# A change to a kernel

A Trainium2 kernel in Tile for eight cores. Each change is traced through the code before it is run; then its result is given, and at the end why.

## The inputs

From the reference program:

~~~python
kernel_name = 'mk_adj_preln_d4_adj_r2_be734c'
~~~

The reference program's inputs, by name, type and shape, before any split over the cores:

~~~text
x: bfloat16 [64, 128, 128]
adj: bfloat16 [64, 128, 128]
nodemask: bfloat16 [64, 128]
L0_gnn_W: bfloat16 [128, 128]
L0_gnn_a: bfloat16 [4, 64]
L1_gnn_eps: bfloat16 [1]
L1_gnn_W1: bfloat16 [128, 256]
L1_gnn_b1: bfloat16 [256]
L1_gnn_W2: bfloat16 [256, 128]
L1_gnn_b2: bfloat16 [128]
L2_gnn_weight: bfloat16 [128, 128]
L2_gnn_bias: bfloat16 [128]
L3_gnn_weight: bfloat16 [5, 128, 128]
L3_gnn_w_ih: bfloat16 [384, 128]
L3_gnn_w_hh: bfloat16 [384, 128]
L3_gnn_b_ih: bfloat16 [384]
L3_gnn_b_hh: bfloat16 [384]
~~~

## The kernel

This version passes the check below.

~~~python
import concourse.bass as bass
from concourse import mybir
from concourse.libnrt import PhysicalAddress, get_dma_mask_from_physical, logical_to_physical_core_id
F32 = mybir.dt.float32
BF16 = mybir.dt.bfloat16
ACTF = mybir.ActivationFunctionType
ALU = mybir.AluOpType
AX = mybir.AxisListType
ET = mybir.EngineType
P = 128
GPC = 8
NG = 4
G = GPC // NG
C = G * P
H = 4
DH = 32
LAYERS = 5
MASKC = -5.0 * 2.0 ** 53
def input_shard_spec():
    ax = ("core_a", "core_b", "hbm")
    return {
        "x": (ax, None, None),
        "adj": (ax, None, None),
        "nodemask": (ax, None),
    }
HOP = 170.0
HOPS = {("PE", "DVE"): 196.0, ("PE", "ACT"): 197.0, ("ACT", "PE"): 174.0, ("DVE", "PE"): 154.0,
        ("DVE", "POOL"): 155.0, ("DVE", "ACT"): 128.0, ("POOL", "DVE"): 70.0, ("ACT", "POOL"): 180.0,
        ("ACT", "DVE"): 152.0, ("POOL", "ACT"): 130.0, ("POOL", "PE"): 110.0,
        ("DVE", "DVE"): 90.0, ("PE", "PE"): 0.0, ("ACT", "ACT"): 60.0, ("POOL", "POOL"): 60.0}
class Op:
    __slots__ = ("choices", "fn", "deps", "users", "prio", "grp", "end", "eng", "left", "name", "at", "idx", "table", "bank", "war")
    def __init__(self, choices, fn, deps, grp, name, idx):
        self.choices = choices
        self.fn = fn
        self.deps = deps
        self.users = []
        self.grp = grp
        self.name = name
        self.end = None
        self.eng = None
        self.prio = 0.0
        self.left = len(deps)
        self.at = 0.0
        self.idx = idx
        self.table = None
class Plan:
    def __init__(self):
        self.ops = []
        self.writer = {}
        self.readers = {}
        self.alias = {}
    def add(self, choices, fn, r=(), w=(), grp=0, name="", table=None, bank=None):
        deps = {}
        for k in r:
            for o in self.writer.get(k, ()):
                deps[o.idx] = o
        for k in w:
            for o in self.writer.get(k, ()):
                deps[o.idx] = o
            for o in self.readers.get(k, ()):
                deps[o.idx] = o
        op = Op(choices, fn, list(deps.values()), grp, name or "/".join(w), len(self.ops))
        op.table = table
        op.bank = bank
        op.war = []
        if bank is not None:
            op.war = [o for o in op.deps if o in self.writer.get(bank.key, ()) or o in self.readers.get(bank.key, ())]
        for d in op.deps:
            d.users.append(op)
        for k in w:
            self.writer[k] = [op]
            self.readers[k] = []
        for k in r:
            self.readers.setdefault(k, []).append(op)
        self.ops.append(op)
        return op
    def schedule(self, bias, slack, weight, phase=1760.0):
        tick = 3413.3
        for op in reversed(self.ops):
            c = min((v / 2.0 if e == "PE" else v) for e, v in op.choices.items())
            op.prio = c + max((u.prio + HOP for u in op.users), default=0.0)
            if op.grp == NG:
                op.prio = -1e9
        for op in self.ops:
            op.left = len(op.deps)
        ready = [o for o in self.ops if not o.left]
        free = {"PE": 400.0, "ACT": 2300.0, "DVE": 400.0, "POOL": 2000.0}
        cols = {}
        fills = [o for o in self.ops if o.bank is not None]
        for o in self.ops:
            o.end = None
        def pe_rate(t):
            k = int((t - phase) // tick)
            if cols.get(k - 1, 0.0) < 3060.0:
                return 1.2
            return 2.4 if cols.get(k - 2, 0.0) < 3060.0 else 1.95
        table = "exp"
        done = []
        while ready:
            cand = []
            for op in ready:
                best = None
                for e, c in op.choices.items():
                    st = free.get(e, 0.0)
                    for d in op.deps:
                        st = max(st, d.end + HOPS.get((d.eng, e), 0.0))
                    if e == "PE":
                        c = c / pe_rate(st)
                    elif e == "ACT" and op.table not in (None, table):
                        c = c + 1283.0
                    cost = st + c * (1.0 + weight.get(e, 0.0))
                    if best is None or cost < best[3]:
                        best = (e, st, c, cost)
                cand.append((best[1], op, best[0], best[2]))
            m = min(c[0] for c in cand)
            while True:
                t = free["PE"]
                k = int((t - phase) // tick)
                d = 128.0 / pe_rate(t) + 3.0
                if t + d > m or cols.get(k, 0.0) > FILL:
                    break
                x = next((o for o in fills if o.end is None and all(
                    w.end is not None and w.end + 250.0 <= t for w in o.war)), None)
                if x is None:
                    break
                f = Op({"PE": 128.0}, x.bank.fill, [], 0, "fill", len(self.ops) + len(done))
                f.eng, f.at, f.end = "PE", t, t + d
                free["PE"] = t + d
                cols[k] = cols.get(k, 0.0) + 128.0
                done.append(f)
            st, op, e, c = max((c for c in cand if c[0] <= m + slack),
                               key=lambda c: c[1].prio + bias[c[1].grp])
            op.eng = e
            op.at = st
            op.end = st + c
            free[e] = op.end
            if e == "ACT" and op.table:
                table = op.table
            if e == "PE":
                k = int((st - phase) // tick)
                cols[k] = cols.get(k, 0.0) + op.choices["PE"]
            done.append(op)
            ready.remove(op)
            for u in op.users:
                u.left -= 1
                if not u.left:
                    ready.append(u)
        done.sort(key=lambda o: (o.at, o.idx))
        self.cols = cols
        return done
def pe(n, k=1):
    return {"PE": float(k * max(60, n + 5))}
def act(n, ptr=0):
    return 50.0 + 0.837 * n + 93.0 * ptr
def dve(n, ptr=0):
    return 66.0 + 1.04 * n + 60.0 * ptr
def kernel(tc, ins, outs):
    nc = tc.nc
    from contextlib import ExitStack
    pl = Plan()
    V, S, T, GP = nc.vector, nc.scalar, nc.tensor, nc.gpsimd
    with ExitStack() as es:
        const = es.enter_context(tc.tile_pool(name="const", bufs=1))
        psum = es.enter_context(tc.tile_pool(name="psum", bufs=1, space=bass.MemoryType.PSUM))
        def sb(shape, dtype, name):
            return const.tile(shape, dtype, name=name, tag=name)
        class Bank:
            def __init__(self, b, shape, dtype):
                self.b = b
                self.key = f"bank{b}"
                self.shape = shape
                self.dtype = dtype
                self.t = None
            def fill(self, e):
                t = self.ap()
                flat = t[:] if len(self.shape) == 2 else t[:].rearrange(
                    ("p a b -> p (a b)", "p a b c -> p (a b c)", "p a b c d -> p (a b c d)")[len(self.shape) - 3])
                T.matmul(flat[:, 0:P], lhsT=onesb[:], rhs=onesb[:], start=True, stop=True, skip_group_check=True)
            def ap(self):
                if self.t is None:
                    self.t = psum.tile(self.shape, self.dtype, tag=f"pb{self.b}", name=f"pb{self.b}")
                return self.t
        def grp_sb(shape, dtype, name):
            return [sb(shape, dtype, f"{name}{i}") for i in range(NG)]
        x_bf = grp_sb([P, G, P], BF16, "x_bf")
        adj_bf = grp_sb([P, G, P], BF16, "adj_bf")
        W_sb = sb([P, P], BF16, "W_sb")
        acol = sb([P, 2], BF16, "acol")
        rows = sb([16, P], BF16, "rows")
        W1_sb = sb([P, 2 * P], BF16, "W1_sb")
        W2_sb = sb([P, 2, P], BF16, "W2_sb")
        eps_sb = sb([P, 1], BF16, "eps_sb")
        b2_sb = sb([P, P], BF16, "b2_sb")
        bias_sb = sb([P, P], BF16, "bias_sb")
        w2_sb = sb([P, P], BF16, "w2_sb")
        Wl_sb = sb([P, LAYERS, P], BF16, "Wl_sb")
        wih_sb = sb([P, 3, P], BF16, "wih_sb")
        whh_sb = sb([P, 3, P], BF16, "whh_sb")
        ident = sb([P, P], BF16, "ident")
        onesb = sb([P, P], BF16, "onesb")
        hm1 = sb([P, H], BF16, "hm1")
        hmask = sb([P, H], BF16, "hmask")
        mhalf = sb([P, G], F32, "mhalf")
        sel = sb([P, H * G, P], BF16, "sel")
        WT = sb([P, P], BF16, "WT")
        amT = sb([P, 3, H], BF16, "amT")
        wa = sb([P, 3, H], BF16, "wa")
        identq = sb([P, P], BF16, "identq")
        cols = sb([P, 16], F32, "cols")
        brz = sb([P, 2], F32, "brz")
        wihT = sb([P, 3, P], BF16, "wihT")
        whhT = sb([P, 3, P], BF16, "whhT")
        ieps = sb([P, P], BF16, "ieps")
        eps1 = sb([P, 1], F32, "eps1")
        warm = sb([P, 1], F32, "warm")
        nMT = grp_sb([P, P], BF16, "nMT")
        mask1 = grp_sb([P, G, P], BF16, "mask1_")
        maskT = grp_sb([P, G, P], BF16, "maskT")
        adjT = grp_sb([P, G, P], BF16, "adjT")
        adjTe = grp_sb([P, G, P], BF16, "adjTe")
        A01 = grp_sb([P, G, P], BF16, "A01_")
        stats = grp_sb([P, G, 6], F32, "stats")
        mv = grp_sb([P, G, 2], F32, "mv")
        ve = grp_sb([P, G], F32, "ve")
        rstd = grp_sb([P, G], F32, "rstd")
        nmr = grp_sb([P, G], F32, "nmr")
        hln = grp_sb([P, G, P], BF16, "hln")
        h0T = grp_sb([P, G, P], BF16, "h0T")
        hpx = grp_sb([P, G, H, DH + 1], BF16, "hpx")
        ei = grp_sb([P, H, G], F32, "ei")
        Rm = grp_sb([P, H, G], F32, "Rm")
        u_ = grp_sb([P, H, G], F32, "u")
        Mx = grp_sb([P, P], BF16, "Mx")
        E = grp_sb([P, H, G, P], BF16, "E")
        rs = grp_sb([P, G, H], F32, "rs")
        tmp = grp_sb([P, G, H, DH], F32, "tmp")
        x1 = grp_sb([P, G, P], F32, "x1_")
        x2 = grp_sb([P, G, P], F32, "x2_")
        x3 = grp_sb([P, G, P], F32, "x3_")
        hhT = grp_sb([P, G, P], BF16, "hhT")
        z1 = grp_sb([P, 2, G, P], BF16, "z1_")
        pT = grp_sb([P, G, P], BF16, "pT")
        hs = [grp_sb([P, G, P], BF16, f"hs{k}_") for k in range(2)]
        m_ = grp_sb([P, G, P], BF16, "m")
        ag = grp_sb([P, G, P], BF16, "ag")
        r_ = grp_sb([P, G, P], BF16, "r")
        z_ = grp_sb([P, G, P], BF16, "z")
        t_ = grp_sb([P, G, P], BF16, "t")
        zh = grp_sb([P, G, P], BF16, "zh")
        zc = grp_sb([P, G, P], BF16, "zc")
        n_ = grp_sb([P, G, P], BF16, "n")
        y_ = grp_sb([P, G, P], BF16, "y")
        x_in = ins["x"].rearrange("g n d -> n g d")
        adj_in = ins["adj"].rearrange("g n d -> n g d")
        nc.vector.memset(onesb[:], 1.0)
        nc.gpsimd.affine_select(out=ident[:], in_=onesb[:], pattern=[[-1, P]],
                                compare_op=ALU.is_equal, fill=0.0, base=0, channel_multiplier=1)
        nc.gpsimd.affine_select(out=hm1[:], in_=onesb[:, 0:H], pattern=[[-DH, H]],
                                compare_op=ALU.is_ge, fill=0.0, base=0, channel_multiplier=1)
        nc.gpsimd.affine_select(out=hmask[:], in_=hm1[:], pattern=[[DH, H]],
                                compare_op=ALU.is_ge, fill=0.0, base=DH - 1, channel_multiplier=-1)
        nc.gpsimd.memset(mhalf[:], -0.5)
        nc.gpsimd.memset(b2_sb[:], 0.0)
        nc.gpsimd.memset(bias_sb[:], 0.0)
        nc.sync.dma_start(out=x_bf[0][:], in_=x_in[:, 0:G, :])
        nc.scalar.dma_start(out=W_sb[:], in_=ins["L0_gnn_W"][:, :])
        nc.sync.dma_start(out=adj_bf[0][:], in_=adj_in[:, 0:G, :])
        for t in range(2):
            nc.sync.dma_start(out=acol[:, t:t + 1], in_=ins["L0_gnn_a"][:, t * DH:(t + 1) * DH])
        for i in range(1, NG):
            nc.sync.dma_start(out=x_bf[i][:], in_=x_in[:, i * G:(i + 1) * G, :])
            nc.sync.dma_start(out=adj_bf[i][:], in_=adj_in[:, i * G:(i + 1) * G, :])
        nc.sync.dma_start(out=eps_sb[:], in_=ins["L1_gnn_eps"].rearrange("(a b) -> a b", a=1).partition_broadcast(P).rearrange("p a b -> p (a b)"))
        nc.sync.dma_start(out=W1_sb[:], in_=ins["L1_gnn_W1"][:, :])
        nc.sync.dma_start(out=W2_sb[:], in_=ins["L1_gnn_W2"].rearrange("(k p) d -> p k d", p=P))
        nc.sync.dma_start(out=rows[0:2, :], in_=ins["L1_gnn_b1"].rearrange("(k p) -> k p", p=P))
        nc.sync.dma_start(out=rows[2:5, :], in_=ins["L3_gnn_b_ih"].rearrange("(k p) -> k p", p=P))
        nc.sync.dma_start(out=rows[5:8, :], in_=ins["L3_gnn_b_hh"].rearrange("(k p) -> k p", p=P))
        nc.sync.dma_start(out=rows[8:16, :], in_=ins["nodemask"][:, :])
        nc.sync.dma_start(out=b2_sb[0:1, :], in_=ins["L1_gnn_b2"].rearrange("(a b) -> a b", a=1))
        nc.sync.dma_start(out=bias_sb[0:1, :], in_=ins["L2_gnn_bias"].rearrange("(a b) -> a b", a=1))
        nc.sync.dma_start(out=w2_sb[:], in_=ins["L2_gnn_weight"][:, :])
        nc.sync.dma_start(out=Wl_sb[:], in_=ins["L3_gnn_weight"].rearrange("l d e -> d l e"))
        nc.sync.dma_start(out=wih_sb[:], in_=ins["L3_gnn_w_ih"].rearrange("(k p) d -> p k d", p=P))
        nc.sync.dma_start(out=whh_sb[:], in_=ins["L3_gnn_w_hh"].rearrange("(k p) d -> p k d", p=P))
        def ld(name, ns):
            pl.add({"LD" + name: ns}, None, w=(name,))
        for i in range(NG):
            ld(f"x{i}", 2480.0 if i == 0 else 4650.0 + 750.0 * (i - 1))
            ld(f"adj{i}", 3200.0 if i == 0 else 5030.0 + 750.0 * (i - 1))
        ld("W", 2950.0)
        ld("acol", 4300.0)
        ld("ident", 1900.0)
        ld("hmask", 2300.0)
        for k, nm in enumerate(("eps", "W1", "W2", "rows", "b2", "bias", "w2", "Wl", "wih", "whh")):
            ld(nm, 7000.0 + 500.0 * k)
        def cp(e, out, in_):
            if e == "ACT":
                S.activation(out=out, in_=in_, func=ACTF.Copy)
            elif e == "DVE":
                V.tensor_copy(out=out, in_=in_)
            else:
                GP.tensor_copy(out=out, in_=in_)
        def relu(e, out, in_):
            if e == "ACT":
                S.activation(out=out, in_=in_, func=ACTF.Relu)
            else:
                V.tensor_scalar(out=out, in0=in_, scalar1=0.0, scalar2=None, op0=ALU.max)
        A = pl.add
        def prep_gat():
            b = Bank(6, [P, P], BF16)
            A(pe(P), lambda e: T.transpose(b.ap()[:], W_sb[:], ident[:]), r=("W", "ident"), w=(b.key,))
            A({"DVE": 132.0}, lambda e: V.tensor_copy(out=WT[:], in_=b.ap()[:]), r=(b.key,), w=("WT",))
            def am(e):
                for t in range(2):
                    V.tensor_tensor(out=amT[:, t, :], in0=hmask[:], in1=acol[:, t:t + 1].to_broadcast([P, H]),
                                    op=ALU.mult)
                V.tensor_scalar(out=amT[:, 2, :], in0=amT[:, 1, :], scalar1=0.25, scalar2=None, op0=ALU.mult)
            A({"DVE": 350.0}, am, r=("acol", "hmask"), w=("amT",))
            b2 = Bank(7, [P, 3 * H], F32)
            A(pe(64), lambda e: T.matmul(b2.ap()[:], lhsT=WT[:], rhs=amT[:].rearrange("p t h -> p (t h)"),
                                         start=True, stop=True), r=("WT", "amT"), w=(b2.key,))
            A({"DVE": 80.0}, lambda e: V.tensor_copy(out=wa[:].rearrange("p t h -> p (t h)"), in_=b2.ap()[:]),
              r=(b2.key,), w=("wa0", "wa1", "waq"))
            A({"DVE": 102.0}, lambda e: V.tensor_scalar(
                out=identq[:], in0=ident[:], scalar1=0.25, scalar2=None, op0=ALU.mult), r=("ident",), w=("identq",))
            A({"POOL": 980.0}, lambda e: GP.tensor_copy(
                out=sel[:], in_=ident[:, 0:H * G].unsqueeze(2).to_broadcast([P, H * G, P])), r=("ident",), w=("sel",))
            for i in range(NG):
                A({"POOL": 140.0}, lambda e, i=i: GP.memset(Mx[i][:], 0.0), w=(f"Mx{i}",))
                A({"POOL": 40.0}, lambda e, i=i: GP.memset(hpx[i][:, :, :, DH:DH + 1], 1.0), w=(f"hpo{i}",))
        def prep_late():
            b = Bank(6, [P, 16], BF16)
            A(pe(16), lambda e: T.transpose(b.ap()[:], rows[:], ident[0:16, 0:16]), r=("rows", "ident"), w=(b.key,))
            A({"DVE": 82.0}, lambda e: V.tensor_copy(out=cols[:], in_=b.ap()[:]), r=(b.key,), w=("cols",))
            A({"DVE": 72.0}, lambda e: V.tensor_tensor(out=brz[:], in0=cols[:, 2:4], in1=cols[:, 5:7], op=ALU.add),
              r=("cols",), w=("brz",))
            for k, (src, dst) in enumerate(((wih_sb, wihT), (whh_sb, whhT))):
                nm = ("wih", "whh")[k]
                gb = Bank(6 + k, [P, 3, P], BF16)
                def tr(e, src=src, gb=gb):
                    for j in range(3):
                        T.transpose(gb.ap()[:, j, :], src[:, j, :], ident[:])
                A(pe(P, 3), tr, r=(nm, "ident"), w=(gb.key,))
                A({"DVE": 266.0, "ACT": 372.0}, lambda e, dst=dst, gb=gb: cp(e, dst[:], gb.ap()[:]),
                  r=(gb.key,), w=(nm + "T",))
        def adj_forms(i):
            A({"DVE": 135.0, "POOL": 1020.0}, lambda e: (GP if e == "POOL" else V).tensor_scalar(
                out=mask1[i][:], in0=adj_bf[i][:], scalar1=0.0, scalar2=MASKC, op0=ALU.is_le, op1=ALU.mult),
              r=(f"adj{i}",), w=(f"mask{i}",), grp=i)
            b = Bank(2 * i + 1, [P, G, P], BF16)
            def tr(e):
                for g in range(G):
                    T.transpose(b.ap()[:, g, :], adj_bf[i][:, g, :], ident[:])
            A(pe(P, G), tr, r=(f"adj{i}", "ident"), w=(b.key,), grp=i)
            A({"DVE": 198.0, "ACT": 264.0}, lambda e: cp(e, adjT[i][:], b.ap()[:]), r=(b.key,), w=(f"adjT{i}",), grp=i)
            A({"DVE": 135.0, "POOL": 1020.0}, lambda e: (GP if e == "POOL" else V).tensor_scalar(
                out=maskT[i][:], in0=adjT[i][:], scalar1=0.0, scalar2=0.25 * MASKC, op0=ALU.is_le, op1=ALU.mult),
              r=(f"adjT{i}",), w=(f"maskT{i}",), grp=i)
        def adj_forms_late(i):
            if i == 0:
                A({"DVE": 70.0}, lambda e: V.tensor_scalar(
                    out=eps1[:], in0=eps_sb[:], scalar1=1.0, scalar2=None, op0=ALU.add), r=("eps",), w=("eps1",))
                A({"DVE": 163.0}, lambda e: V.tensor_scalar(
                    out=ieps[:], in0=ident[:], scalar1=eps1[:], scalar2=None, op0=ALU.mult),
                  r=("ident", "eps1"), w=("ieps",))
            A({"POOL": 623.0, "DVE": 202.0},
              lambda e: (GP if e == "POOL" else V).tensor_tensor(
                  out=adjTe[i][:], in0=adjT[i][:], in1=ieps[:].unsqueeze(1).to_broadcast([P, G, P]), op=ALU.add),
              r=(f"adjT{i}", "ieps"), w=(f"adjTe{i}",), grp=i)
            A({"DVE": 135.0, "POOL": 1020.0},
              lambda e: (GP if e == "POOL" else V).tensor_scalar(
                  out=A01[i][:], in0=adj_bf[i][:], scalar1=0.0, scalar2=0.0, op0=ALU.is_equal, op1=ALU.is_equal),
              r=(f"adj{i}",), w=(f"A01{i}",), grp=i)
        def ln(i, x, xk, relu_in_apply):
            def bn(e):
                for g in range(G):
                    V.bn_stats(out=stats[i][:, g, :], in_=x[:, g, :])
                for g in range(G):
                    V.bn_aggr(out=mv[i][:, g, :], in_=stats[i][:, g, :])
                V.tensor_scalar(out=ve[i][:], in0=mv[i][:, :, 1], scalar1=1e-5, scalar2=None, op0=ALU.add)
            A({"DVE": 800.0}, bn, r=(xk,), w=(f"mv{i}",), grp=i)
            A({"POOL": 664.0}, lambda e: GP.tensor_tensor(out=rstd[i][:], in0=ve[i][:], in1=mhalf[:], op=ALU.pow),
              r=(f"mv{i}",), w=(f"rstd{i}",), grp=i)
            def nm(e):
                V.scalar_tensor_tensor(out=nmr[i][:], in0=mv[i][:, :, 0], scalar=-1.0, in1=rstd[i][:],
                                       op0=ALU.mult, op1=ALU.mult)
            def app(e):
                if e == "ACT":
                    for g in range(G):
                        S.activation(out=hln[i][:, g, :], in_=x[:, g, :],
                                     func=ACTF.Relu if relu_in_apply else ACTF.Identity,
                                     bias=nmr[i][:, g:g + 1], scale=rstd[i][:, g:g + 1])
                else:
                    for g in range(G):
                        V.tensor_scalar(out=hln[i][:, g, :], in0=x[:, g, :], scalar1=mv[i][:, g, 0:1],
                                        scalar2=rstd[i][:, g:g + 1], op0=ALU.subtract, op1=ALU.mult)
                    if relu_in_apply:
                        V.tensor_scalar(out=hln[i][:], in0=hln[i][:], scalar1=0.0, scalar2=None, op0=ALU.max)
            if relu_in_apply:
                A({"DVE": 80.0}, nm, r=(f"mv{i}", f"rstd{i}"), w=(f"nmr{i}",), grp=i)
                A({"ACT": G * 387.0, "DVE": 640.0}, app, r=(f"mv{i}", f"rstd{i}", f"nmr{i}", xk), w=(f"hln{i}",), grp=i)
            else:
                A({"DVE": G * 250.0}, app, r=(f"mv{i}", f"rstd{i}", xk), w=(f"hln{i}",), grp=i)
        def transpose_relu(i, bno, dst, dk):
            b = Bank(bno, [P, G, P], BF16)
            def tr(e):
                for g in range(G):
                    T.transpose(b.ap()[:, g, :], hln[i][:, g, :], ident[:])
            A(pe(P, G), tr, r=(f"hln{i}", "ident"), w=(b.key,), grp=i)
            A({"DVE": 198.0, "ACT": 264.0}, lambda e: relu(e, dst[:], b.ap()[:]), r=(b.key,), w=(dk,), grp=i)
        def gat(i):
            b0, b1 = 2 * i, 2 * i + 1
            ln(i, x_bf[i], f"x{i}", False)
            transpose_relu(i, b0, h0T[i], f"h0T{i}")
            hk = f"h0T{i}"
            hb = Bank(b1, [P, 2, G, H, DH], F32)
            def hp(e):
                first = True
                for g in range(G):
                    T.matmul(hb.ap()[:, 0, g].rearrange("p h d -> p (h d)"), lhsT=h0T[i][:, g, :], rhs=W_sb[:],
                             start=(g == 0), stop=False, skip_group_check=True)
                for g in range(G):
                    T.matmul(hb.ap()[:, 1, g, :, 0], lhsT=h0T[i][:, g, :], rhs=wa[:, 0, :], start=False,
                             stop=(g == G - 1), skip_group_check=True)
            A({"PE": 380.0}, hp, r=(hk, "W", "wa0"), w=(hb.key,), grp=i)
            A({"DVE": 75.0}, lambda e: V.tensor_copy(
                out=ei[i][:], in_=hb.ap()[:, 1, :, :, 0].rearrange("p g h -> p h g")),
              r=(hb.key,), w=(f"ei{i}",), grp=i)
            A({"ACT": 264.0, "DVE": 332.0}, lambda e: cp(e, hpx[i][:, :, :, 0:DH], hb.ap()[:, 0]),
              r=(hb.key,), w=(f"hpx{i}",), grp=i)
            for h2 in range(2):
                rb = Bank((b0, b1)[h2], [P, 2, G, P], F32)
                def rr(e, rb=rb, h2=h2):
                    for k in range(2):
                        T.matmul(rb.ap()[:, k], lhsT=ident[:], rhs=mask1[i][:], start=(k == 0), stop=False,
                                 skip_group_check=True)
                    for k in range(2):
                        T.matmul(rb.ap()[:, k], lhsT=wa[:, 1, h2 * 2 + k:h2 * 2 + k + 1].to_broadcast([P, P]), rhs=h0T[i][:], start=False, stop=(k == 1),
                                 skip_group_check=True)
                A(pe(C, 4), rr, r=(hk, f"mask{i}", "wa1"), w=(rb.key,), grp=i)
                A({"DVE": 598.0}, lambda e, rb=rb, h2=h2: V.tensor_reduce(
                    out=Rm[i][:, h2 * 2:h2 * 2 + 2, :], in_=rb.ap()[:], axis=AX.X, op=ALU.max),
                  r=(rb.key,), w=(f"Rm{i}{h2}",), grp=i)
            def mx(e):
                V.tensor_tensor(out=u_[i][:], in0=ei[i][:], in1=Rm[i][:], op=ALU.add)
                V.tensor_scalar(out=u_[i][:], in0=u_[i][:], scalar1=0.0, scalar2=None, op0=ALU.max)
                V.scalar_tensor_tensor(out=Mx[i][:, 0:H * G], in0=Rm[i][:].rearrange("p h g -> p (h g)"), scalar=-0.25, in1=u_[i][:].rearrange("p h g -> p (h g)"),
                                       op0=ALU.mult, op1=ALU.subtract)
            A({"DVE": 480.0}, mx, r=(f"Rm{i}0", f"Rm{i}1", f"ei{i}"), w=(f"Mx{i}",), grp=i)
            zbs = [Bank(b0, [P, 2, G, P], F32), Bank(b1, [P, 2, G, P], F32)]
            def zz(e, h2):
                zb = zbs[h2].ap()
                for k in range(2):
                    T.matmul(zb[:, k], lhsT=wa[:, 0, h2 * 2 + k:h2 * 2 + k + 1].to_broadcast([P, P]), rhs=h0T[i][:], start=(k == 0), stop=False,
                             skip_group_check=True)
                for g in range(G):
                    T.matmul(zb[:, :, g, :], lhsT=h0T[i][:, g, :], rhs=wa[:, 1, h2 * 2:h2 * 2 + 2].unsqueeze(2).to_broadcast([P, 2, P]), start=False,
                             stop=(g == G - 1), skip_group_check=True)
            A(pe(C, 4), lambda e: zz(e, 0), r=(hk, "wa0", "wa1"), w=(zbs[0].key,), grp=i)
            A({"DVE": 602.0}, lambda e: V.scalar_tensor_tensor(
                out=zbs[0].ap()[:], in0=zbs[0].ap()[:], scalar=0.0,
                in1=maskT[i][:].unsqueeze(1).to_broadcast([P, 2, G, P]), op0=ALU.max, op1=ALU.add),
              r=(f"maskT{i}",), w=(zbs[0].key,), grp=i)
            mb = Bank(b1, [P, P], BF16)
            A(pe(P), lambda e: T.transpose(mb.ap()[:], Mx[i][:], ident[:]),
              r=(f"Mx{i}", "ident"), w=(mb.key,), grp=i)
            A({"DVE": 132.0}, lambda e: V.tensor_copy(out=nMT[i][:], in_=mb.ap()[:]),
              r=(mb.key,), w=(f"nMT{i}",), grp=i)
            A(pe(C, 4), lambda e: zz(e, 1), r=(hk, "wa0", "wa1"), w=(zbs[1].key,), grp=i)
            A({"ACT": 478.0}, lambda e: S.activation(out=zbs[1].ap()[:], in_=zbs[1].ap()[:], func=ACTF.Relu),
              w=(zbs[1].key,), grp=i)
            for h2 in range(2):
                def lin(e, h2=h2):
                    zb = zbs[h2].ap()
                    for g in range(G):
                        T.matmul(zb[:, :, g, :], lhsT=h0T[i][:, g, :], rhs=wa[:, 2, h2 * 2:h2 * 2 + 2].unsqueeze(2).to_broadcast([P, 2, P]), start=False,
                                 stop=False, skip_group_check=True)
                        if h2 == 1:
                            T.matmul(zb[:, :, g, :], lhsT=mask1[i][:, g, :],
                                     rhs=identq[:].unsqueeze(1).to_broadcast([P, 2, P]), start=False, stop=False,
                                     skip_group_check=True)
                    for g in range(G):
                        for k in range(2):
                            T.matmul(zb[:, k, g, :], lhsT=sel[:, (h2 * 2 + k) * G + g, :], rhs=nMT[i][:], start=False,
                                     stop=(g == G - 1 and k == 1), skip_group_check=True)
                A(pe(C, 4 + 2 * h2), lin, r=(hk, f"mask{i}", "waq", "identq", "sel", f"nMT{i}"),
                  w=(zbs[h2].key,), grp=i)
                A({"ACT": 478.0}, lambda e, h2=h2: S.activation(
                    out=E[i][:, h2 * 2:h2 * 2 + 2], in_=zbs[h2].ap()[:], func=ACTF.Exp, scale=0.8),
                  r=(zbs[h2].key,), w=(f"E{i}{h2}",), grp=i, table="exp")
            ob = Bank(b0, [P, G, H, DH + 1], F32)
            def av(e, h2):
                for k in range(2):
                    for g in range(G):
                        hd = 2 * h2 + k
                        T.matmul(ob.ap()[:, g, hd, :], lhsT=E[i][:, hd, g, :], rhs=hpx[i][:, g, hd, :],
                                 start=True, stop=True)
            A({"PE": 250.0}, lambda e: av(e, 0), r=(f"E{i}0", f"hpx{i}", f"hpo{i}"), w=(ob.key,), grp=i)
            A({"PE": 250.0}, lambda e: av(e, 1), r=(f"E{i}1", f"hpx{i}", f"hpo{i}"), w=(ob.key,), grp=i)
            def o1(e):
                V.reciprocal(out=rs[i][:], in_=ob.ap()[:, :, :, DH])
                V.tensor_tensor(out=tmp[i][:], in0=ob.ap()[:, :, :, 0:DH],
                                in1=rs[i][:].unsqueeze(3).to_broadcast([P, G, H, DH]), op=ALU.mult)
            A({"DVE": 580.0}, o1, r=(ob.key,), w=(f"tmp{i}",), grp=i)
            A({"DVE": 335.0, "POOL": 610.0}, lambda e: (GP if e == "POOL" else V).tensor_tensor(
                out=x1[i][:], in0=tmp[i][:].rearrange("p g h d -> p g (h d)"), in1=x_bf[i][:], op=ALU.add),
              r=(f"tmp{i}", f"x{i}"), w=(f"x1{i}",), grp=i)
        def gin(i):
            b0, b1 = 2 * i, 2 * i + 1
            ln(i, x1[i], f"x1{i}", True)
            b = Bank(b1, [P, G, P], F32)
            def agg(e):
                for g in range(G):
                    T.matmul(b.ap()[:, g, :], lhsT=hln[i][:, g, :], rhs=adjTe[i][:, g, :], start=True, stop=True)
            A(pe(P, G), agg, r=(f"hln{i}", f"adjTe{i}"), w=(b.key,), grp=i, bank=b)
            A({"ACT": 264.0, "DVE": 332.0}, lambda e: cp(e, hhT[i][:], b.ap()[:]), r=(b.key,), w=(f"hhT{i}",), grp=i)
            zp = Bank(b0, [P, 2, G, P], F32)
            def w1(e):
                for k in range(2):
                    T.matmul(zp.ap()[:, k], lhsT=W1_sb[:, k * P:(k + 1) * P], rhs=hhT[i][:], start=(k == 0),
                             stop=(k == 1), skip_group_check=True)
            A(pe(C, 2), w1, r=(f"hhT{i}", "W1"), w=(zp.key,), grp=i, bank=zp)
            for k in range(2):
                def rl(e, k=k):
                    if e == "ACT":
                        S.activation(out=z1[i][:, k], in_=zp.ap()[:, k], func=ACTF.Relu, bias=cols[:, k:k + 1])
                    else:
                        V.tensor_scalar(out=z1[i][:, k], in0=zp.ap()[:, k], scalar1=cols[:, k:k + 1], scalar2=0.0,
                                        op0=ALU.add, op1=ALU.max)
                A({"ACT": 358.0, "DVE": 394.0}, rl, r=(zp.key, "cols"), w=(f"z1{i}{k}",), grp=i)
            ob = Bank(b1, [P, G, P], F32)
            def w2(e):
                T.matmul(ob.ap()[:], lhsT=onesb[:], rhs=b2_sb[:].unsqueeze(1).to_broadcast([P, G, P]),
                         start=True, stop=False)
                for k in range(2):
                    for g in range(G):
                        T.matmul(ob.ap()[:, g, :], lhsT=z1[i][:, k, g, :], rhs=W2_sb[:, k, :], start=False,
                                 stop=(g == G - 1 and k == 1))
            A(pe(P, 6), w2, r=(f"z1{i}0", f"z1{i}1", "b2", "W2"), w=(ob.key,), grp=i, bank=ob)
            A({"DVE": 335.0}, lambda e: V.tensor_tensor(out=x2[i][:], in0=ob.ap()[:], in1=x1[i][:], op=ALU.add),
              r=(ob.key, f"x1{i}"), w=(f"x2{i}",), grp=i)
        def gcn(i):
            b0, b1 = 2 * i, 2 * i + 1
            ln(i, x2[i], f"x2{i}", True)
            b = Bank(b0, [P, G, P], F32)
            def agg(e):
                for g in range(G):
                    T.matmul(b.ap()[:, g, :], lhsT=hln[i][:, g, :], rhs=adjT[i][:, g, :], start=True, stop=True)
            A(pe(P, G), agg, r=(f"hln{i}", f"adjT{i}"), w=(b.key,), grp=i, bank=b)
            A({"ACT": 264.0, "DVE": 332.0}, lambda e: cp(e, pT[i][:], b.ap()[:]), r=(b.key,), w=(f"pT{i}",), grp=i)
            ob = Bank(b1, [P, G, P], F32)
            def w2(e):
                T.matmul(ob.ap()[:], lhsT=onesb[:], rhs=bias_sb[:].unsqueeze(1).to_broadcast([P, G, P]),
                         start=True, stop=False)
                for g in range(G):
                    T.matmul(ob.ap()[:, g, :], lhsT=pT[i][:, g, :], rhs=w2_sb[:], start=False, stop=(g == G - 1))
            A(pe(P, 4), w2, r=(f"pT{i}", "bias", "w2"), w=(ob.key,), grp=i, bank=ob)
            A({"DVE": 335.0}, lambda e: V.tensor_tensor(out=x3[i][:], in0=ob.ap()[:], in1=x2[i][:], op=ALU.add),
              r=(ob.key, f"x2{i}"), w=(f"x3{i}",), grp=i)
        def gru_layer(i, l):
            hT, hk = hs[(l + 1) % 2][i], f"hs{(l + 1) % 2}{i}"
            b0, b1 = 2 * i, 2 * i + 1
            bb = Bank(b1, [P, 2, G, P], F32)
            def mm(e):
                for g in range(G):
                    T.matmul(bb.ap()[:, 0, g, :], lhsT=hT[:, g, :], rhs=Wl_sb[:, l, :], start=(g == 0), stop=False,
                             skip_group_check=True)
            A(pe(P, G), mm, r=(hk, "Wl"), w=(bb.key,), grp=i, bank=bb)
            A({"ACT": 264.0, "DVE": 332.0}, lambda e: cp(e, m_[i][:], bb.ap()[:, 0]), r=(bb.key,), w=(f"m{i}",), grp=i)
            ba = Bank(b0, [P, 2, G, P], F32)
            def hh(e):
                for k in range(2):
                    T.matmul(ba.ap()[:, k], lhsT=whhT[:, k, :], rhs=hT[:], start=(k == 0), stop=False,
                             skip_group_check=True)
            A(pe(C, 2), hh, r=(hk, "whhT"), w=(ba.key,), grp=i, bank=ba)
            def agg(e):
                for g in range(G):
                    T.matmul(bb.ap()[:, 1, g, :], lhsT=m_[i][:, g, :], rhs=A01[i][:, g, :], start=False,
                             stop=(g == G - 1), skip_group_check=True)
            A(pe(P, G), agg, r=(f"m{i}", f"A01{i}"), w=(bb.key,), grp=i)
            A({"ACT": 264.0, "DVE": 332.0}, lambda e: cp(e, ag[i][:], bb.ap()[:, 1]), r=(bb.key,), w=(f"ag{i}",), grp=i)
            def ih(e):
                for k in range(2):
                    T.matmul(ba.ap()[:, k], lhsT=wihT[:, k, :], rhs=ag[i][:], start=False, stop=(k == 1),
                             skip_group_check=True)
            A(pe(C, 2), ih, r=(f"ag{i}", "wihT"), w=(ba.key,), grp=i)
            A({"ACT": 358.0}, lambda e: S.activation(out=r_[i][:], in_=ba.ap()[:, 0], func=ACTF.Sigmoid, bias=brz[:, 0:1]),
              r=(ba.key, "brz"), w=(f"r{i}",), grp=i, table="sig")
            bc = Bank(b1, [P, 2, G, P], F32)
            def hn(e):
                T.matmul(bc.ap()[:, 0], lhsT=whhT[:, 2, :], rhs=hT[:], start=True, stop=False, skip_group_check=True)
                T.matmul(bc.ap()[:, 1], lhsT=wihT[:, 2, :], rhs=ag[i][:], start=False, stop=False,
                         skip_group_check=True)
            A(pe(C, 2), hn, r=(hk, "whhT", f"ag{i}", "wihT"), w=(bc.key,), grp=i)
            A({"DVE": 394.0}, lambda e: V.scalar_tensor_tensor(
                out=t_[i][:], in0=bc.ap()[:, 0], scalar=cols[:, 7:8], in1=r_[i][:], op0=ALU.add, op1=ALU.mult),
              r=(bc.key, f"r{i}", "cols"), w=(f"t{i}",), grp=i)
            A({"ACT": 358.0}, lambda e: S.activation(out=z_[i][:], in_=ba.ap()[:, 1], func=ACTF.Sigmoid, bias=brz[:, 1:2]),
              r=(ba.key, "brz"), w=(f"z{i}",), grp=i, table="sig")
            A({"POOL": 625.0, "DVE": 202.0}, lambda e: (GP if e == "POOL" else V).tensor_tensor(
                out=zh[i][:], in0=z_[i][:], in1=hT[:], op=ALU.mult), r=(f"z{i}", hk), w=(f"zh{i}",), grp=i)
            A({"POOL": 363.0, "DVE": 135.0}, lambda e: (GP if e == "POOL" else V).tensor_scalar(
                out=zc[i][:], in0=z_[i][:], scalar1=-1.0, scalar2=1.0, op0=ALU.mult, op1=ALU.add),
              r=(f"z{i}",), w=(f"zc{i}",), grp=i)
            A(pe(C), lambda e: T.matmul(bc.ap()[:, 1], lhsT=ident[:], rhs=t_[i][:], start=False, stop=True,
                                        skip_group_check=True), r=(f"t{i}",), w=(bc.key,), grp=i)
            A({"ACT": 358.0}, lambda e: S.activation(out=n_[i][:], in_=bc.ap()[:, 1], func=ACTF.Tanh, bias=cols[:, 4:5]),
              r=(bc.key, "cols"), w=(f"n{i}",), grp=i)
            A({"DVE": 202.0}, lambda e: V.tensor_tensor(out=n_[i][:], in0=n_[i][:], in1=zc[i][:], op=ALU.mult),
              r=(f"zc{i}",), w=(f"n{i}",), grp=i)
            ho = hs[l % 2][i]
            A({"DVE": 202.0}, lambda e: V.tensor_tensor(out=ho[:], in0=n_[i][:], in1=zh[i][:], op=ALU.add),
              r=(f"n{i}", f"zh{i}"), w=(f"hs{l % 2}{i}",), grp=i)
        def finish(i):
            hT, hk = hs[(LAYERS + 1) % 2][i], f"hs{(LAYERS + 1) % 2}{i}"
            ob = Bank(2 * i, [P, G, P], F32)
            def tr(e):
                for g in range(G):
                    T.matmul(ob.ap()[:, g, :], lhsT=hT[:, g, :], rhs=ident[:], start=True, stop=True)
            A(pe(P, G), tr, r=(hk,), w=(ob.key,), grp=i)
            def fin(e):
                for g in range(G):
                    V.scalar_tensor_tensor(out=y_[i][:, g, :], in0=ob.ap()[:, g, :],
                                           scalar=cols[:, 8 + i * G + g:9 + i * G + g], in1=x3[i][:, g, :],
                                           op0=ALU.mult, op1=ALU.add)
            A({"DVE": 520.0}, fin, r=(ob.key, "cols", f"x3{i}"), w=(f"y{i}",), grp=i)
        wb = Bank(4, [P, G, P], F32)
        for k in range(NWARM):
            A(pe(2 * P - 5), lambda e: T.matmul(
                wb.ap()[:], lhsT=onesb[:], rhs=onesb[:].unsqueeze(1).to_broadcast([P, G, P]),
                start=True, stop=True), w=(wb.key,), grp=NG)
        prep_gat()
        for i in range(NG):
            adj_forms(i)
        prep_late()
        for i in range(NG):
            gat(i)
            adj_forms_late(i)
        for i in range(NG):
            gin(i)
        for i in range(NG):
            gcn(i)
        for i in range(NG):
            ln(i, x3[i], f"x3{i}", False)
            transpose_relu(i, 2 * i, hs[1][i], f"hs1{i}")
        for l in range(LAYERS):
            for i in range(NG):
                gru_layer(i, l)
        for i in range(NG):
            finish(i)
        order = pl.schedule(BIAS, SLACK, WEIGHT)
        gath = [nc.dram_tensor(f"gath{i}", [8, G, P, P], BF16) for i in range(NG)]
        out = outs[0].rearrange("(r i g) n d -> i r g n d", r=8, i=NG)
        with tc.collective(replica_groups=[list(range(8))], shared_outs=[t[:] for t in gath], sems=NG) as cc:
            def send(i):
                for arm in tc.SwitchCoreId([ET.Pool, ET.SP], n=512):
                    rank = arm.logical % 8
                    base = arm.logical - rank
                    root = logical_to_physical_core_id(base, arm.node_id_4, trn_type="TRN2")
                    total = 0
                    for r in range(1, 8):
                        src = logical_to_physical_core_id(base + r, arm.node_id_4, trn_type="TRN2")
                        mask = get_dma_mask_from_physical(src, root)
                        total += bin(mask).count("1")
                        if r == rank:
                            pa = PhysicalAddress.from_phys(root)
                            cc.remote_dma(gath[i][rank].rearrange("g n d -> n g d"), y_[i][:],
                                          remote_sem=cc.sems[i], pid=pa.pnc, routing_id=pa.rid,
                                          dma_engine_mask=mask)
                    if rank == 0:
                        cc.wait_entry_barrier(synchronizes=[gath[i][:]])
                        nc.sync.dma_start(out=out[i][0].rearrange("g n d -> n g d"), in_=y_[i][:])
                        cc.wait_inc(cc.sems[i], total, acquire=[gath[i][:]])
                        nc.sync.dma_start(out=out[i][1:8], in_=gath[i][1:8])
            with tc.manual_schedule(engines={ET.PE, ET.Activation, ET.DVE, ET.Pool}):
                nc.scalar.activation(out=warm[:], in_=onesb[:, 0:1], func=ACTF.Exp)
                for op in order:
                    if op.fn is not None:
                        op.fn(op.eng)
                    if op.name[0] == "y":
                        send(op.grp)
BIAS = [9000.0, 6000.0, 3000.0, 0.0, 0.0]
SLACK = 40.0
WEIGHT = {"DVE": 0.6, "ACT": 0.3}
NWARM = 20
FILL = 3800.0
~~~

## The check

Each version is built for the chip and then run in the instruction-level simulator with its race detector on. The run must end, and the outputs must be finite and agree with the reference within bounds. A version can fail by a data race, a semaphore race, a deadlock, NaN or inf, wrong values, a read of memory that it has not written, or a refusal by the build. The simulator fills memory that was never written with NaN and refuses most reads of bytes that still belong to an earlier tile. Tile gives a tile its slot at its first write; tiles of one tag take their slots in the order in which the code first writes them, while other ready work may be reordered; a deadlock over slots is found when the kernel is built. The race detector takes semaphore waits and drains, with what follows from them, as order. Queue order serves between TensorE's matmuls and transposes, except in the row-tile case below; on another engine it does not order a compute instruction's write after an earlier compute instruction's read, whatever the distance. It also counts as data races, when nothing orders them, two engines on one PSUM bank and 32-partition quadrant, reads included; two matmuls from different row tiles of one tiling mode into one bank and quadrant; and two Pool instructions in which different Q7 cores both read or both write the same 16 partitions, the cores being counted from each operand's start partition. A wait on an engine's compute instruction covers its earlier compute instructions. Most reads of SBUF or PSUM bytes last written under another tensor's name are refused, padding included.

## Change 1, to the kernel above

~~~diff
--- before.py
+++ after.py
@@ -187,11 +187,12 @@
         adj_bf = grp_sb([P, G, P], BF16, "adj_bf")
         W_sb = sb([P, P], BF16, "W_sb")
         acol = sb([P, 2], BF16, "acol")
-        rows = sb([16, P], BF16, "rows")
+        rows = sb([14, P], BF16, "rows")
         W1_sb = sb([P, 2 * P], BF16, "W1_sb")
         W2_sb = sb([P, 2, P], BF16, "W2_sb")
         eps_sb = sb([P, 1], BF16, "eps_sb")
         b2_sb = sb([P, P], BF16, "b2_sb")
+        b1_sb = sb([P, 2, P], BF16, "b1_sb")
         bias_sb = sb([P, P], BF16, "bias_sb")
         w2_sb = sb([P, P], BF16, "w2_sb")
         Wl_sb = sb([P, LAYERS, P], BF16, "Wl_sb")
@@ -207,7 +208,7 @@
         amT = sb([P, 3, H], BF16, "amT")
         wa = sb([P, 3, H], BF16, "wa")
         identq = sb([P, P], BF16, "identq")
-        cols = sb([P, 16], F32, "cols")
+        cols = sb([P, 14], F32, "cols")
         brz = sb([P, 2], F32, "brz")
         wihT = sb([P, 3, P], BF16, "wihT")
         whhT = sb([P, 3, P], BF16, "whhT")
@@ -262,6 +263,7 @@
                                 compare_op=ALU.is_ge, fill=0.0, base=DH - 1, channel_multiplier=-1)
         nc.gpsimd.memset(mhalf[:], -0.5)
         nc.gpsimd.memset(b2_sb[:], 0.0)
+        nc.gpsimd.memset(b1_sb[:], 0.0)
         nc.gpsimd.memset(bias_sb[:], 0.0)
         nc.sync.dma_start(out=x_bf[0][:], in_=x_in[:, 0:G, :])
         nc.scalar.dma_start(out=W_sb[:], in_=ins["L0_gnn_W"][:, :])
@@ -274,10 +276,10 @@
         nc.sync.dma_start(out=eps_sb[:], in_=ins["L1_gnn_eps"].rearrange("(a b) -> a b", a=1).partition_broadcast(P).rearrange("p a b -> p (a b)"))
         nc.sync.dma_start(out=W1_sb[:], in_=ins["L1_gnn_W1"][:, :])
         nc.sync.dma_start(out=W2_sb[:], in_=ins["L1_gnn_W2"].rearrange("(k p) d -> p k d", p=P))
-        nc.sync.dma_start(out=rows[0:2, :], in_=ins["L1_gnn_b1"].rearrange("(k p) -> k p", p=P))
-        nc.sync.dma_start(out=rows[2:5, :], in_=ins["L3_gnn_b_ih"].rearrange("(k p) -> k p", p=P))
-        nc.sync.dma_start(out=rows[5:8, :], in_=ins["L3_gnn_b_hh"].rearrange("(k p) -> k p", p=P))
-        nc.sync.dma_start(out=rows[8:16, :], in_=ins["nodemask"][:, :])
+        nc.sync.dma_start(out=rows[0:3, :], in_=ins["L3_gnn_b_ih"].rearrange("(k p) -> k p", p=P))
+        nc.sync.dma_start(out=rows[3:6, :], in_=ins["L3_gnn_b_hh"].rearrange("(k p) -> k p", p=P))
+        nc.sync.dma_start(out=rows[6:14, :], in_=ins["nodemask"][:, :])
+        nc.sync.dma_start(out=b1_sb[0:1, :, :], in_=ins["L1_gnn_b1"].rearrange("(a k p) -> a k p", a=1, k=2))
         nc.sync.dma_start(out=b2_sb[0:1, :], in_=ins["L1_gnn_b2"].rearrange("(a b) -> a b", a=1))
         nc.sync.dma_start(out=bias_sb[0:1, :], in_=ins["L2_gnn_bias"].rearrange("(a b) -> a b", a=1))
         nc.sync.dma_start(out=w2_sb[:], in_=ins["L2_gnn_weight"][:, :])
@@ -293,7 +295,7 @@
         ld("acol", 4300.0)
         ld("ident", 1900.0)
         ld("hmask", 2300.0)
-        for k, nm in enumerate(("eps", "W1", "W2", "rows", "b2", "bias", "w2", "Wl", "wih", "whh")):
+        for k, nm in enumerate(("eps", "W1", "W2", "rows", "b1", "b2", "bias", "w2", "Wl", "wih", "whh")):
             ld(nm, 7000.0 + 500.0 * k)
         def cp(e, out, in_):
             if e == "ACT":
@@ -331,10 +333,10 @@
                 A({"POOL": 140.0}, lambda e, i=i: GP.memset(Mx[i][:], 0.0), w=(f"Mx{i}",))
                 A({"POOL": 40.0}, lambda e, i=i: GP.memset(hpx[i][:, :, :, DH:DH + 1], 1.0), w=(f"hpo{i}",))
         def prep_late():
-            b = Bank(6, [P, 16], BF16)
-            A(pe(16), lambda e: T.transpose(b.ap()[:], rows[:], ident[0:16, 0:16]), r=("rows", "ident"), w=(b.key,))
+            b = Bank(6, [P, 14], BF16)
+            A(pe(16), lambda e: T.transpose(b.ap()[:], rows[:], ident[0:14, 0:14]), r=("rows", "ident"), w=(b.key,))
             A({"DVE": 82.0}, lambda e: V.tensor_copy(out=cols[:], in_=b.ap()[:]), r=(b.key,), w=("cols",))
-            A({"DVE": 72.0}, lambda e: V.tensor_tensor(out=brz[:], in0=cols[:, 2:4], in1=cols[:, 5:7], op=ALU.add),
+            A({"DVE": 72.0}, lambda e: V.tensor_tensor(out=brz[:], in0=cols[:, 0:2], in1=cols[:, 3:5], op=ALU.add),
               r=("cols",), w=("brz",))
             for k, (src, dst) in enumerate(((wih_sb, wihT), (whh_sb, whhT))):
                 nm = ("wih", "whh")[k]
@@ -379,12 +381,13 @@
                     V.bn_stats(out=stats[i][:, g, :], in_=x[:, g, :])
                 for g in range(G):
                     V.bn_aggr(out=mv[i][:, g, :], in_=stats[i][:, g, :])
-                V.tensor_scalar(out=ve[i][:], in0=mv[i][:, :, 1], scalar1=1e-5, scalar2=None, op0=ALU.add)
-            A({"DVE": 800.0}, bn, r=(xk,), w=(f"mv{i}",), grp=i)
-            A({"POOL": 664.0}, lambda e: GP.tensor_tensor(out=rstd[i][:], in0=ve[i][:], in1=mhalf[:], op=ALU.pow),
-              r=(f"mv{i}",), w=(f"rstd{i}",), grp=i)
+            A({"DVE": 605.0}, bn, r=(xk,), w=(f"mv{i}",), grp=i)
+            def pw(e):
+                GP.tensor_scalar(out=ve[i][:], in0=mv[i][:, :, 1], scalar1=1e-5, scalar2=None, op0=ALU.add)
+                GP.tensor_tensor(out=rstd[i][:], in0=ve[i][:], in1=mhalf[:], op=ALU.pow)
+            A({"POOL": 830.0}, pw, r=(f"mv{i}",), w=(f"rstd{i}",), grp=i)
             def nm(e):
-                V.scalar_tensor_tensor(out=nmr[i][:], in0=mv[i][:, :, 0], scalar=-1.0, in1=rstd[i][:],
+                (GP if e == "POOL" else V).scalar_tensor_tensor(out=nmr[i][:], in0=mv[i][:, :, 0], scalar=-1.0, in1=rstd[i][:],
                                        op0=ALU.mult, op1=ALU.mult)
             def app(e):
                 if e == "ACT":
@@ -399,7 +402,7 @@
                     if relu_in_apply:
                         V.tensor_scalar(out=hln[i][:], in0=hln[i][:], scalar1=0.0, scalar2=None, op0=ALU.max)
             if relu_in_apply:
-                A({"DVE": 80.0}, nm, r=(f"mv{i}", f"rstd{i}"), w=(f"nmr{i}",), grp=i)
+                A({"POOL": 120.0}, nm, r=(f"mv{i}", f"rstd{i}"), w=(f"nmr{i}",), grp=i)
                 A({"ACT": G * 387.0, "DVE": 640.0}, app, r=(f"mv{i}", f"rstd{i}", f"nmr{i}", xk), w=(f"hln{i}",), grp=i)
             else:
                 A({"DVE": G * 250.0}, app, r=(f"mv{i}", f"rstd{i}", xk), w=(f"hln{i}",), grp=i)
@@ -444,11 +447,12 @@
                     out=Rm[i][:, h2 * 2:h2 * 2 + 2, :], in_=rb.ap()[:], axis=AX.X, op=ALU.max),
                   r=(rb.key,), w=(f"Rm{i}{h2}",), grp=i)
             def mx(e):
-                V.tensor_tensor(out=u_[i][:], in0=ei[i][:], in1=Rm[i][:], op=ALU.add)
-                V.tensor_scalar(out=u_[i][:], in0=u_[i][:], scalar1=0.0, scalar2=None, op0=ALU.max)
-                V.scalar_tensor_tensor(out=Mx[i][:, 0:H * G], in0=Rm[i][:].rearrange("p h g -> p (h g)"), scalar=-0.25, in1=u_[i][:].rearrange("p h g -> p (h g)"),
+                X = GP if e == "POOL" else V
+                X.tensor_tensor(out=u_[i][:], in0=ei[i][:], in1=Rm[i][:], op=ALU.add)
+                X.tensor_scalar(out=u_[i][:], in0=u_[i][:], scalar1=0.0, scalar2=None, op0=ALU.max)
+                X.scalar_tensor_tensor(out=Mx[i][:, 0:H * G], in0=Rm[i][:].rearrange("p h g -> p (h g)"), scalar=-0.25, in1=u_[i][:].rearrange("p h g -> p (h g)"),
                                        op0=ALU.mult, op1=ALU.subtract)
-            A({"DVE": 480.0}, mx, r=(f"Rm{i}0", f"Rm{i}1", f"ei{i}"), w=(f"Mx{i}",), grp=i)
+            A({"DVE": 480.0, "POOL": 560.0}, mx, r=(f"Rm{i}0", f"Rm{i}1", f"ei{i}"), w=(f"Mx{i}",), grp=i)
             zbs = [Bank(b0, [P, 2, G, P], F32), Bank(b1, [P, 2, G, P], F32)]
             def zz(e, h2):
                 zb = zbs[h2].ap()
@@ -519,17 +523,13 @@
             zp = Bank(b0, [P, 2, G, P], F32)
             def w1(e):
                 for k in range(2):
-                    T.matmul(zp.ap()[:, k], lhsT=W1_sb[:, k * P:(k + 1) * P], rhs=hhT[i][:], start=(k == 0),
+                    T.matmul(zp.ap()[:, k], lhsT=b1_sb[:, k, :], rhs=onesb[:].unsqueeze(1).to_broadcast([P, G, P]),
+                             start=(k == 0), stop=False, skip_group_check=True)
+                for k in range(2):
+                    T.matmul(zp.ap()[:, k], lhsT=W1_sb[:, k * P:(k + 1) * P], rhs=hhT[i][:], start=False,
                              stop=(k == 1), skip_group_check=True)
-            A(pe(C, 2), w1, r=(f"hhT{i}", "W1"), w=(zp.key,), grp=i, bank=zp)
-            for k in range(2):
-                def rl(e, k=k):
-                    if e == "ACT":
-                        S.activation(out=z1[i][:, k], in_=zp.ap()[:, k], func=ACTF.Relu, bias=cols[:, k:k + 1])
-                    else:
-                        V.tensor_scalar(out=z1[i][:, k], in0=zp.ap()[:, k], scalar1=cols[:, k:k + 1], scalar2=0.0,
-                                        op0=ALU.add, op1=ALU.max)
-                A({"ACT": 358.0, "DVE": 394.0}, rl, r=(zp.key, "cols"), w=(f"z1{i}{k}",), grp=i)
+            A(pe(C, 4), w1, r=(f"hhT{i}", "W1", "b1"), w=(zp.key,), grp=i, bank=zp)
+            A({"ACT": 478.0, "DVE": 598.0}, lambda e: relu(e, z1[i][:], zp.ap()[:]), r=(zp.key,), w=(f"z1{i}",), grp=i)
             ob = Bank(b1, [P, G, P], F32)
             def w2(e):
                 T.matmul(ob.ap()[:], lhsT=onesb[:], rhs=b2_sb[:].unsqueeze(1).to_broadcast([P, G, P]),
@@ -538,7 +538,7 @@
                     for g in range(G):
                         T.matmul(ob.ap()[:, g, :], lhsT=z1[i][:, k, g, :], rhs=W2_sb[:, k, :], start=False,
                                  stop=(g == G - 1 and k == 1))
-            A(pe(P, 6), w2, r=(f"z1{i}0", f"z1{i}1", "b2", "W2"), w=(ob.key,), grp=i, bank=ob)
+            A(pe(P, 6), w2, r=(f"z1{i}", "b2", "W2"), w=(ob.key,), grp=i, bank=ob)
             A({"DVE": 335.0}, lambda e: V.tensor_tensor(out=x2[i][:], in0=ob.ap()[:], in1=x1[i][:], op=ALU.add),
               r=(ob.key, f"x1{i}"), w=(f"x2{i}",), grp=i)
         def gcn(i):
@@ -595,7 +595,7 @@
                          skip_group_check=True)
             A(pe(C, 2), hn, r=(hk, "whhT", f"ag{i}", "wihT"), w=(bc.key,), grp=i)
             A({"DVE": 394.0}, lambda e: V.scalar_tensor_tensor(
-                out=t_[i][:], in0=bc.ap()[:, 0], scalar=cols[:, 7:8], in1=r_[i][:], op0=ALU.add, op1=ALU.mult),
+                out=t_[i][:], in0=bc.ap()[:, 0], scalar=cols[:, 5:6], in1=r_[i][:], op0=ALU.add, op1=ALU.mult),
               r=(bc.key, f"r{i}", "cols"), w=(f"t{i}",), grp=i)
             A({"ACT": 358.0}, lambda e: S.activation(out=z_[i][:], in_=ba.ap()[:, 1], func=ACTF.Sigmoid, bias=brz[:, 1:2]),
               r=(ba.key, "brz"), w=(f"z{i}",), grp=i, table="sig")
@@ -606,7 +606,7 @@
               r=(f"z{i}",), w=(f"zc{i}",), grp=i)
             A(pe(C), lambda e: T.matmul(bc.ap()[:, 1], lhsT=ident[:], rhs=t_[i][:], start=False, stop=True,
                                         skip_group_check=True), r=(f"t{i}",), w=(bc.key,), grp=i)
-            A({"ACT": 358.0}, lambda e: S.activation(out=n_[i][:], in_=bc.ap()[:, 1], func=ACTF.Tanh, bias=cols[:, 4:5]),
+            A({"ACT": 358.0}, lambda e: S.activation(out=n_[i][:], in_=bc.ap()[:, 1], func=ACTF.Tanh, bias=cols[:, 2:3]),
               r=(bc.key, "cols"), w=(f"n{i}",), grp=i)
             A({"DVE": 202.0}, lambda e: V.tensor_tensor(out=n_[i][:], in0=n_[i][:], in1=zc[i][:], op=ALU.mult),
               r=(f"zc{i}",), w=(f"n{i}",), grp=i)
@@ -623,7 +623,7 @@
             def fin(e):
                 for g in range(G):
                     V.scalar_tensor_tensor(out=y_[i][:, g, :], in0=ob.ap()[:, g, :],
-                                           scalar=cols[:, 8 + i * G + g:9 + i * G + g], in1=x3[i][:, g, :],
+                                           scalar=cols[:, 6 + i * G + g:7 + i * G + g], in1=x3[i][:, g, :],
                                            op0=ALU.mult, op1=ALU.add)
             A({"DVE": 520.0}, fin, r=(ob.key, "cols", f"x3{i}"), w=(f"y{i}",), grp=i)
         wb = Bank(4, [P, G, P], F32)
~~~

### Trace

1. The hunks in diff order.
   - `rows` goes from 16 to 14 partitions, and `b1_sb` [P, 2, P] BF16 is new.
   - `cols` goes from 16 to 14 columns.
   - A Pool memset of `b1_sb` is added.
   - DMAs fill `rows[0:3]`, `rows[3:6]`, `rows[6:14]` and `b1_sb[0:1]`.
   - An `ld("b1")` entry joins the plan.
   - `prep_late` transposes 14 rows, and `brz` uses columns 0:2 and 3:5.
   - In `ln`, the epsilon add moves from DVE to Pool beside the pow, and `nm` moves to Pool.
   - `mx` may run on Pool.
   - `w1` adds two bias matmuls to `zp`, and one relu replaces two biased ones. `w2` reads the key `z1{i}`.
   - The column indices 7, 4 and 8+ become 5, 2 and 6+.

2. Is all of `rows` written before the transpose? The DMAs cover 0–2, 3–5 and 6–13, which is 14 rows. `b_ih` and `b_hh` give three rows each through `"(k p) -> k p"` with p=128, and nodemask gives eight. The transpose reads `rows[:]` [14, 128] with `ident[0:14, 0:14]` into a [P, 14] BF16 bank tile. The Trainium skill warns that a 2-byte transpose writes slots in pairs. Fourteen is even and the tile starts on a word, so every pair is aligned. `cols[:]` is [P, 14], which matches the copy.

3. Are the column meanings right?
   - Columns 0,1,2 hold b_ih for r,z,n; columns 3,4,5 hold b_hh for r,z,n; columns 6–13 hold the node mask.
   - `brz` = `cols[:, 0:2]` + `cols[:, 3:5]` gives r and z sums.
   - The `t_` op takes `cols[:, 5:6]`, the b_hh n part. Tanh takes `cols[:, 2:3]`, the b_ih n part.
   - `fin` takes `6 + i * G + g`: i=0,g=0 gives 6; i=1,g=1 gives 9; i=3,g=1 gives 13, with end 14. All are in bounds.
   - The other old users of `cols`, columns 0 and 1, were in `rl`, which is removed.

4. Is `b1_sb` fully written? `nc.gpsimd.memset(b1_sb[:], 0.0)` covers it, then the DMA writes partition 0. The source `"(a k p) -> a k p"` with a=1,k=2 turns 256 values into [1, 2, 128]. That is the feature order the old `rows[0:2]` had. The memset is traced earlier, so the write-after-write dependency puts the DMA second. The dtype situation matches the b2 load, from a weight of the same family into BF16, so no new cast is seen.

5. What does the bias matmul compute? `lhsT=b1_sb[:, k, :]` is [128, 128] and rhs is ones [128, 2, 128]. The output at (m, n) is the sum over partitions of b1_sb[p, k, m], which equals b1[k*128+m]. In `zp` the partition is the hidden feature, as the old per-partition bias required. The value is the same bf16 b1, so precision is kept.

6. Do the flags of `zp` hold? The tile is 2*2*128*4 = 2048 bytes, one bank. The issue order is as follows.
   - Bias k=0 with start=True clears the bank's bits and writes columns 0–255.
   - Bias k=1 with start=False meets clear bits, overwrites columns 256–511 and sets them.
   - W1 k=0 and W1 k=1 with start=False add.

   No second start clears a half. A filler matmul may have written columns 0–127 first, but the starting bias matmul clears its bits. TensorE matmuls complete in program order, so the sums are right.

7. Does the joined relu cover its readers? `relu(e, z1[i][:], zp.ap()[:])` has both sides [P, 2, 2, 128], and 512 fp32 inputs lie in one bank. The write is SBUF BF16, so the PSUM narrow-write rule is not touched. `w2` needs both halves and names `z1{i}`. No printed line still reads `z1{i}0` or `z1{i}1`. The next writer of bank b0, `agg` in `gcn`, takes the relu as a reader through `zp.key`.

8. Is the new Pool pair in `ln` ordered? `ve` is written by `GP.tensor_scalar` and read by `GP.tensor_tensor`. Both operands start at partition 0, so each Q7 core reads its own 16 partitions. Tile also records the read-after-write. `mv[i][:, :, 1]` is written in DVE's `bn` and waited for across engines. `ve` is written again only at the group's next `ln`. Is that write ordered after the previous pow's read? The pow's `rstd` is consumed by `app`, whose output leads to the next `x1`/`x2`/`x3` and its `bn`, which Pool waits for before the next `ve` write. That chain closes it.

9. Is `nm` on Pool sound? Its operands are `mv[:, :, 0]`, `rstd` and `nmr`, all SBUF fp32 [P, 2]. Pool has no PSUM access, and none is asked for. ACT reads `nmr` after a tracked dependency. The DVE form of `app` ignores `nmr`. The next `nmr` write follows the same chain through `hln`; where `app` ran on DVE, no reader of `nmr` is outstanding.

10. Is `mx` legal on Pool? `ei` and `Rm` were copied or reduced into SBUF by DVE; `u_` and `Mx` are SBUF. The in-place max names identical addresses. `Mx[i][:, 0:8]` follows the Pool memset of all 128 columns through key `Mx{i}`, so the transpose reads written bytes. Does `scalar_tensor_tensor` exist on Pool? The Trainium skill does not say. It uses mult and subtract over SBUF with immediate scalars. The form is an ordinary two-input elementwise one, but some doubt of a build refusal stays.

11. Can the new order break slots or hang? `schedule` still places each op at or after every dependency's end, and the sort on `at` keeps that order. A fill needs `w.end + 250.0 <= t` for all war ops and `t + d <= m`, so it opens a tile only after the old one's last reader and before its own op. `ld("b1")` has no function. Its name does not begin with "y", so `send` still fires once per group, in the same order on every core. Rank 0's waits need other ranks' sends, and the printed sends of those ranks need nothing from later Pool work of rank 0. No cycle appears.

12. Space: `b1_sb` adds 512 bytes per partition. The growth is small.

13. Weighing: every index, flag and key closes. The riskiest new access is the unstarted k=1 half of `zp`, closed by `start=(k == 0), stop=False` on the bias matmuls with `start=False` on both W1 matmuls. The residue is Pool's acceptance of `scalar_tensor_tensor`, a build matter. The forecast is a pass.

Verdict before the run: it passes the check (chance of passing: 86 in 100).

### Result

The version was refused by the build.

~~~text
ValueError: I-467: Engine Pool is invalid for TensorScalarPtr instruction. Must be DVE. A scalar_tensor_tensor runs only on the Vector engine (DVE), and the compiler refuses the program. Use nc.vector.scalar_tensor_tensor
~~~

## Trying a fix

Step 10 raised this doubt, though step 9 missed it: I-467 refuses `scalar_tensor_tensor` on Pool. Change 1 put it there twice, in `nm` and `mx`; the message does not say which was met. Pool needs separate `tensor_scalar` and `tensor_tensor` calls, keeping both moves; DVE may keep the fused form there.

~~~diff
--- before.py
+++ after.py
@@ -388,6 +388,6 @@
             A({"POOL": 830.0}, pw, r=(f"mv{i}",), w=(f"rstd{i}",), grp=i)
             def nm(e):
-                (GP if e == "POOL" else V).scalar_tensor_tensor(out=nmr[i][:], in0=mv[i][:, :, 0], scalar=-1.0, in1=rstd[i][:],
-                                       op0=ALU.mult, op1=ALU.mult)
+                GP.tensor_scalar(out=nmr[i][:], in0=mv[i][:, :, 0], scalar1=-1.0, scalar2=None, op0=ALU.mult)
+                GP.tensor_tensor(out=nmr[i][:], in0=nmr[i][:], in1=rstd[i][:], op=ALU.mult)
             def app(e):
                 if e == "ACT":
@@ -451,6 +451,10 @@
                 X.tensor_tensor(out=u_[i][:], in0=ei[i][:], in1=Rm[i][:], op=ALU.add)
                 X.tensor_scalar(out=u_[i][:], in0=u_[i][:], scalar1=0.0, scalar2=None, op0=ALU.max)
-                X.scalar_tensor_tensor(out=Mx[i][:, 0:H * G], in0=Rm[i][:].rearrange("p h g -> p (h g)"), scalar=-0.25, in1=u_[i][:].rearrange("p h g -> p (h g)"),
-                                       op0=ALU.mult, op1=ALU.subtract)
+                if e == "POOL":
+                    GP.tensor_scalar(out=Rm[i][:], in0=Rm[i][:], scalar1=-0.25, scalar2=None, op0=ALU.mult)
+                    GP.tensor_tensor(out=Mx[i][:, 0:H * G], in0=Rm[i][:].rearrange("p h g -> p (h g)"), in1=u_[i][:].rearrange("p h g -> p (h g)"), op=ALU.subtract)
+                else:
+                    V.scalar_tensor_tensor(out=Mx[i][:, 0:H * G], in0=Rm[i][:].rearrange("p h g -> p (h g)"), scalar=-0.25, in1=u_[i][:].rearrange("p h g -> p (h g)"),
+                                           op0=ALU.mult, op1=ALU.subtract)
             A({"DVE": 480.0, "POOL": 560.0}, mx, r=(f"Rm{i}0", f"Rm{i}1", f"ei{i}"), w=(f"Mx{i}",), grp=i)
             zbs = [Bank(b0, [P, 2, G, P], F32), Bank(b1, [P, 2, G, P], F32)]
~~~

No fused call is left on Pool. Negation and scaling by -0.25 are exact in fp32, so the values stay; `Rm` may be overwritten because `mx` is its only reader and `u_` is formed first. All operands start at partition 0, and no space is added. The remaining risk is a second refusal, such as Pool rejecting another operation, or a fault in the bias rework that the build refusal hid. A pass is the likelier outcome. Chance of passing: 85 in 100.

The patched version passed the check.

The pass confirms that the build accepts the split form in `nm`; the patched version was not run on a chip. The patch cures the fault for the check and keeps both moves, giving up one fused call for two instructions in each Pool arm. The costs 120.0 and 560.0 still count the shorter forms and could be raised. Nothing printed shows that `schedule` chose POOL for `mx`, so that arm alone is not proven.

## Why change 1 failed

The build's rule decides the case: `scalar_tensor_tensor` is an instruction of the Vector engine alone, whatever memory its operands lie in. Before the change the planned choices protected both lines: `nm` had only `{"DVE": 80.0}` and `mx` only `{"DVE": 480.0}`, each calling `V`. Afterwards `nm` broke the rule on every schedule, since POOL was its only choice, and `mx` only where POOL was chosen.

On a chip. The build refuses this version, so no program exists and nothing reaches a chip.

The trace in hindsight. Step 10 asked the right question, "Does `scalar_tensor_tensor` exist on Pool?", but set the doubt low because the form is "an ordinary two-input elementwise one". That resemblance was the unchecked assumption. Step 9 had the certain case, `nm` with the single choice `{"POOL": 120.0}`, but tested only memory placement and ordering, and did not ask whether Pool accepts the instruction itself. Step 13 then ranked a PSUM flag question above it.

The code before the change gave a hint, not proof: some `tensor_tensor` adds and multiplies and some `tensor_scalar` calls had `(GP if e == "POOL" else V)` with a POOL cost, while every `scalar_tensor_tensor` was on `V` with only a DVE choice. Several of those read PSUM, which Pool cannot reach, but the calls in `nm` and `mx` used SBUF operands alone and were still DVE only. The patched version follows that hint, with `tensor_scalar` and `tensor_tensor` on Pool.

Steps 2, 3 and 6, on the rows, columns and flags, hold.

To carry over. When a change moves an instruction from the Vector engine to Pool, check that the instruction itself is accepted there, apart from its operands; a `scalar_tensor_tensor` is accepted only on DVE, and `tensor_scalar` plus `tensor_tensor` is the form that this kernel's patched version uses on Pool.
